# Final phase: layer-norm statistics, residual loads and stage order of the closing pipeline

A Trainium2 kernel in raw Bass, reviewed for correctness before it was run.

## The reference

~~~python
import numpy as np
import jax
import jax.numpy as jnp
def _softmax(x, axis=-1):
    return jax.nn.softmax(x, axis=axis)
def _gelu(x):
    return jax.nn.gelu(x, approximate=True)
def _silu(x):
    return jax.nn.silu(x)
def _sigmoid(x):
    return jax.nn.sigmoid(x)
def _layernorm(x, axis=-1, eps=1e-05):
    m = jnp.mean(x, axis=axis, keepdims=True)
    v = jnp.var(x, axis=axis, keepdims=True)
    return (x - m) / jnp.sqrt(v + eps)
def _scatter_add(tgt, idx, src, axis=0):
    return tgt.at[idx].add(src)
def _segment_sum(src, seg, n):
    return jax.ops.segment_sum(src, seg, n)
kernel_name = 'mk_seq_preln_d1_jaxref_r4_46ddff'
def setup_inputs(seed: int=0):
    np.random.seed(seed)
    _w = jnp.asarray
    def _L0_attn_setup():
        import jax, jax.numpy as jnp
        import numpy as np
        B, L, D, H = (1, 512, 256, 16)
        d = D // H
        def _forward(x, Wqkv_w, Wqkv_b, out_w, out_b, W_static, Lambda_raw, Gamma, gate_w1, gate_b1, gate_w2, gate_b2):
            Bb, Ll, Dm = x.shape
            Hh = Gamma.shape[0]
            dd = Dm // Hh
            scale = 1.0 / np.sqrt(dd)
            qkv = (x @ Wqkv_w + Wqkv_b).reshape(Bb, Ll, 3, Hh, dd)
            q = jnp.transpose(qkv[:, :, 0], (0, 2, 1, 3))
            k = jnp.transpose(qkv[:, :, 1], (0, 2, 1, 3))
            v = jnp.transpose(qkv[:, :, 2], (0, 2, 1, 3))
            scores = jnp.einsum('bhid,bhjd->bhij', q, k) * scale
            causal_mask = jnp.triu(jnp.full((Ll, Ll), -10000.0, dtype=scores.dtype), 1)
            attn = jax.nn.softmax(scores + causal_mask, axis=-1)
            y_softmax = jnp.einsum('bhij,bhjd->bhid', attn, v)
            retention = 1.0 - jax.nn.sigmoid(Lambda_raw)
            k_stp = k * scale
            def step(state, inp):
                q_t, k_t, v_t = inp
                hebbian = v_t[..., :, None] * k_t[..., None, :]
                state = retention * state + Gamma * hebbian
                y_t = jnp.einsum('bhij,bhj->bhi', W_static + state, q_t)
                return (state, y_t)
            state0 = jnp.zeros((Bb, Hh, dd, dd), x.dtype)
            qT = jnp.moveaxis(q, 2, 0)
            kT = jnp.moveaxis(k_stp, 2, 0)
            vT = jnp.moveaxis(v, 2, 0)
            _, ys = jax.lax.scan(step, state0, (qT, kT, vT))
            y_stp = jnp.moveaxis(ys, 0, 2)
            g = jax.nn.gelu(x @ gate_w1 + gate_b1, approximate=False)
            alpha = jax.nn.sigmoid(g @ gate_w2 + gate_b2)
            alpha = jnp.transpose(alpha, (0, 2, 1))[..., None]
            y = alpha * y_softmax + (1.0 - alpha) * y_stp
            y = jnp.transpose(y, (0, 2, 1, 3)).reshape(Bb, Ll, Dm)
            return y @ out_w + out_b
        key = jax.random.key(seed)
        ks = jax.random.split(key, 8)
        s = 1.0 / np.sqrt(D)
        return {'x': jax.random.normal(ks[0], (B, L, D), jnp.float32), 'Wqkv_w': jax.random.normal(ks[1], (D, 3 * D), jnp.float32) * s, 'Wqkv_b': jnp.zeros((3 * D,), jnp.float32), 'out_w': jax.random.normal(ks[2], (D, D), jnp.float32) * s, 'out_b': jnp.zeros((D,), jnp.float32), 'W_static': jnp.zeros((H, d, d), jnp.float32), 'Lambda_raw': jax.random.uniform(ks[3], (H, d, d), jnp.float32, -3.0, 3.0), 'Gamma': jax.random.uniform(ks[4], (H, d, d), jnp.float32, -0.5 / np.sqrt(d), 0.5 / np.sqrt(d)), 'gate_w1': jax.random.normal(ks[5], (D, D // 2), jnp.float32) * s, 'gate_b1': jnp.zeros((D // 2,), jnp.float32), 'gate_w2': jax.random.normal(ks[6], (D // 2, H), jnp.float32) * (1.0 / np.sqrt(D // 2)), 'gate_b2': jnp.zeros((H,), jnp.float32)}
    _L0_attn_in = _L0_attn_setup()
    def _L0_ffn_setup():
        import jax, jax.numpy as jnp
        import numpy as np
        FP8_MAX = 448.0
        def quant_fp8(x):
            amax = jnp.max(jnp.abs(x)).astype(jnp.float32)
            scale = jnp.minimum(FP8_MAX / jnp.maximum(amax, 1e-12), FP8_MAX)
            x_fp8 = jnp.clip(x * scale, -FP8_MAX, FP8_MAX).astype(jnp.float8_e4m3fn)
            return (x_fp8, 1.0 / scale)
        key = jax.random.key(seed)
        k1, k2, k3 = jax.random.split(key, 3)
        B, S, IN, OUT = (4, 2048, 256, 256)
        input = jax.random.normal(k1, (B, S, IN), dtype=jnp.float32)
        bound = 1.0 / np.sqrt(IN)
        weight = jax.random.uniform(k2, (OUT, IN), dtype=jnp.float32, minval=-bound, maxval=bound)
        bias = jax.random.uniform(k3, (OUT,), dtype=jnp.float32, minval=-bound, maxval=bound)
        return {'input': input, 'weight': weight, 'bias': bias}
    _L0_ffn_in = _L0_ffn_setup()
    _d = {'L0_attn_x': _L0_attn_in['x'], 'L0_attn_Wqkv_w': _L0_attn_in['Wqkv_w'], 'L0_attn_Wqkv_b': _L0_attn_in['Wqkv_b'], 'L0_attn_out_w': _L0_attn_in['out_w'], 'L0_attn_out_b': _L0_attn_in['out_b'], 'L0_attn_W_static': _L0_attn_in['W_static'], 'L0_attn_Lambda_raw': _L0_attn_in['Lambda_raw'], 'L0_attn_Gamma': _L0_attn_in['Gamma'], 'L0_attn_gate_w1': _L0_attn_in['gate_w1'], 'L0_attn_gate_b1': _L0_attn_in['gate_b1'], 'L0_attn_gate_w2': _L0_attn_in['gate_w2'], 'L0_attn_gate_b2': _L0_attn_in['gate_b2'], 'L0_ffn_weight': _L0_ffn_in['weight'], 'L0_ffn_bias': _L0_ffn_in['bias']}
    _x0 = _d['L0_attn_x']
    _d['L0_attn_x'] = jax.random.normal(jax.random.fold_in(jax.random.key(seed), 1), (1, 4096, 256), dtype=_x0.dtype)
    del _x0
    return _d
def reference(L0_attn_x, L0_attn_Wqkv_w, L0_attn_Wqkv_b, L0_attn_out_w, L0_attn_out_b, L0_attn_W_static, L0_attn_Lambda_raw, L0_attn_Gamma, L0_attn_gate_w1, L0_attn_gate_b1, L0_attn_gate_w2, L0_attn_gate_b2, L0_ffn_weight, L0_ffn_bias):
    def _L0_attn_ref(x, Wqkv_w, Wqkv_b, out_w, out_b, W_static, Lambda_raw, Gamma, gate_w1, gate_b1, gate_w2, gate_b2):
        import jax, jax.numpy as jnp
        import numpy as np
        B, L, D, H = (1, 512, 256, 16)
        d = D // H
        def _forward(x, Wqkv_w, Wqkv_b, out_w, out_b, W_static, Lambda_raw, Gamma, gate_w1, gate_b1, gate_w2, gate_b2):
            Bb, Ll, Dm = x.shape
            Hh = Gamma.shape[0]
            dd = Dm // Hh
            scale = 1.0 / np.sqrt(dd)
            qkv = (x @ Wqkv_w + Wqkv_b).reshape(Bb, Ll, 3, Hh, dd)
            q = jnp.transpose(qkv[:, :, 0], (0, 2, 1, 3))
            k = jnp.transpose(qkv[:, :, 1], (0, 2, 1, 3))
            v = jnp.transpose(qkv[:, :, 2], (0, 2, 1, 3))
            scores = jnp.einsum('bhid,bhjd->bhij', q, k) * scale
            causal_mask = jnp.triu(jnp.full((Ll, Ll), -10000.0, dtype=scores.dtype), 1)
            attn = jax.nn.softmax(scores + causal_mask, axis=-1)
            y_softmax = jnp.einsum('bhij,bhjd->bhid', attn, v)
            retention = 1.0 - jax.nn.sigmoid(Lambda_raw)
            k_stp = k * scale
            def step(state, inp):
                q_t, k_t, v_t = inp
                hebbian = v_t[..., :, None] * k_t[..., None, :]
                state = retention * state + Gamma * hebbian
                y_t = jnp.einsum('bhij,bhj->bhi', W_static + state, q_t)
                return (state, y_t)
            state0 = jnp.zeros((Bb, Hh, dd, dd), x.dtype)
            qT = jnp.moveaxis(q, 2, 0)
            kT = jnp.moveaxis(k_stp, 2, 0)
            vT = jnp.moveaxis(v, 2, 0)
            _, ys = jax.lax.scan(step, state0, (qT, kT, vT))
            y_stp = jnp.moveaxis(ys, 0, 2)
            g = jax.nn.gelu(x @ gate_w1 + gate_b1, approximate=False)
            alpha = jax.nn.sigmoid(g @ gate_w2 + gate_b2)
            alpha = jnp.transpose(alpha, (0, 2, 1))[..., None]
            y = alpha * y_softmax + (1.0 - alpha) * y_stp
            y = jnp.transpose(y, (0, 2, 1, 3)).reshape(Bb, Ll, Dm)
            return y @ out_w + out_b
        return _forward(x, Wqkv_w, Wqkv_b, out_w, out_b, W_static, Lambda_raw, Gamma, gate_w1, gate_b1, gate_w2, gate_b2)
    def _L0_ffn_ref(input, weight, bias):
        import jax, jax.numpy as jnp
        import numpy as np
        FP8_MAX = 448.0
        def quant_fp8(x):
            amax = jnp.max(jnp.abs(x)).astype(jnp.float32)
            scale = jnp.minimum(FP8_MAX / jnp.maximum(amax, 1e-12), FP8_MAX)
            x_fp8 = jnp.clip(x * scale, -FP8_MAX, FP8_MAX).astype(jnp.float8_e4m3fn)
            return (x_fp8, 1.0 / scale)
        prev_shape = input.shape
        x2d = input.reshape(-1, weight.shape[1])
        w_fp8, w_scale = quant_fp8(weight)
        x_fp8, x_scale = quant_fp8(x2d)
        acc = jnp.matmul(x_fp8.astype(jnp.float32), w_fp8.astype(jnp.float32).T)
        out2d = (acc * (x_scale * w_scale) + bias).astype(jnp.bfloat16)
        out = out2d.reshape(*prev_shape[:-1], weight.shape[0]).astype(input.dtype)
        return out
    x = L0_attn_x
    x = x + _L0_attn_ref(_layernorm(x, axis=-1), L0_attn_Wqkv_w, L0_attn_Wqkv_b, L0_attn_out_w, L0_attn_out_b, L0_attn_W_static, L0_attn_Lambda_raw, L0_attn_Gamma, L0_attn_gate_w1, L0_attn_gate_b1, L0_attn_gate_w2, L0_attn_gate_b2)
    x = x + _L0_ffn_ref(_layernorm(x, axis=-1), L0_ffn_weight, L0_ffn_bias)
    return x
_drawn_inputs = setup_inputs
def setup_inputs(seed=0):
    import zlib
    import numpy as np
    out = dict(_drawn_inputs(seed))
    spreads = {'L0_attn_Wqkv_b': (0.0, 0.1),
     'L0_attn_out_b': (0.0, 0.1),
     'L0_attn_W_static': (0.0, 0.1),
     'L0_attn_gate_b1': (0.0, 0.653),
     'L0_attn_gate_b2': (0.0, 0.567)}
    factors = {}
    for name, (base, spread) in spreads.items():
        noise = np.random.default_rng([zlib.crc32(name.encode()), seed]).standard_normal(out[name].shape)
        drawn = base * np.exp(spread * noise) if base else spread * noise
        out[name] = jnp.asarray(drawn.astype(out[name].dtype))
    for name, factor in factors.items():
        out[name] = (out[name] * factor).astype(out[name].dtype)
    return out
~~~

## The kernel before

This version passed the check below.

Parts that the change does not touch are left out, as marked.

~~~python
import struct
from contextlib import ExitStack
import concourse.bass as bass
from concourse import mybir
F32 = mybir.dt.float32
BF16 = mybir.dt.bfloat16
F16 = mybir.dt.float16
I32 = mybir.dt.int32
ALU = mybir.AluOpType
ACT = mybir.ActivationFunctionType
AX = mybir.AxisListType
P = 128
T, D, H = 4096, 256, 16
HD = D // H
CH = 512
NCH = T // CH
TPC = CH // P
NT = T // P
GH = 4
NG = H // GH
HALF = 2
HPH = H // HALF
GATE = D // 2
VW = 32
VN = HD + 1
SPLIT_Q = (0, 0, 1)
SPLIT_K = (0, 1, 0)
KS = len(SPLIT_Q) * HD
KR = KS + 2
SIDES = 2
SIDE = P // SIDES
PAIRS = GH // SIDES
GAIN = 64.0
SHIFT_UNIT = 2.0 ** 15
SHIFT_UNITS = struct.unpack("f", 2 * struct.pack("e", SHIFT_UNIT))[0]
X_GAIN = 2.0 ** 10
W_GAIN = 2.0 ** 13
SPLIT_PRODUCTS = ((0, 0), (0, 1), (1, 0))
SCALE = HD ** -0.5
SCORE_SCALE = SCALE / GAIN ** 2
MASKED = -10000.0 / SCORE_SCALE
EPS = 1e-5
# ... lines 43 to 45 left out
EXPONENT_BITS = 0x7F800000
ORDER = (3, 4, 5, 6, 7, 2, 1, 0)
FIRST = 5
FIRST_USERS = 3
LONG_END = 1 + max(s for s in range(NCH) if ORDER[s] >= FIRST)
KEY_TILES = tuple(TPC * (c + 1) for c in ORDER)
TILE_AT = tuple(sum(KEY_TILES[:s]) for s in range(NCH))
TILES = sum(KEY_TILES)
MAXES = tuple(GH * TPC * (c + 1) for c in ORDER)
MAX_AT = tuple(sum(MAXES[:s]) for s in range(NCH))
N_MAX = sum(MAXES)
ITEMS = [(s, n) for s in range(NCH) for n in range(MAXES[s])]
AHEAD = MAXES[0] + MAXES[1]
SHIFT_LEAD = 1
OUT_LEAD = 2
BLOCKS = CH // 4
PAIR = CH // 2
PLACES = 2
Q_PAD = CH + PLACES
UNITS = 64
SWEEP = 16
N_SWEEPS = UNITS // SWEEP
BATCH = 4
N_BATCHES = UNITS // BATCH
SWEEP_BATCHES = SWEEP // BATCH
BURST = 2 * BATCH
N_BURSTS = UNITS // BURST
SWEEP_BURSTS = SWEEP // BURST
STATES = 4
PERIOD = TILES // N_BATCHES
LAST_PERIOD = 8
SLOT_AT, V_AFTER, KQ_AFTER, LAG_AFTER = 4, 1, 1, 2
P_SLOTS = 3
V_LAG = 2
GATES_AT, PREFETCH_AT, PREFETCHED = 126, 130, 2
WHOLE = 2
S_BANKS = 3
M_BANKS = 4
O_BANK = S_BANKS + M_BANKS
O_SPARE, SPARE_FROM = S_BANKS, 5
PLAIN_TILE = "USSMMvSSMMw"
BURST_TILE = "USSMMRMMSSMMV"
SCAN_TILE = "USSRvSSMMw"
LAG_TILE = "USSMMVSSMMR"
ALL_BANKS = S_BANKS + M_BANKS
RING = 2 * BATCH
UNITS_PER_CHUNK = 7
STORES_PER_CHUNK = 16 * (3 + 2 + 1)
LOADS_PER_CHUNK = 16 * 2
N_SCALE = 6
N_WEIGHTS = 11
PAD = 1024
STACK_LOADS = SIDES * len(SPLIT_K)
SHIFTED = 16 * 2 * SIDES
FIRST_USE = {0: "first", 2: "long", 3: "rest"}
LOADS = {
# ... lines 102 to 114 left out
PAIRS_FIRST = MAXES[0] // SIDES
PAIRS_AT = {5: (3, 4, 5, 5), 6: (0, 0, 1, 2, 3, 4, 5), 7: (0, 0, 1, 2, 2, 3, 4, 4, 5)}
PROJ_BANK, FIRST_MAX_BANK, TAIL_MAX_BANK, ROWS_BANK = 2, 4, 0, 6
EARLY_PAIRS = {6: 1}
MAX_BANKS = (FIRST_MAX_BANK, TAIL_MAX_BANK)
EARLY = [name for name in LOADS if LOADS[name][2] < 0]
LATER = [name for name in LOADS if LOADS[name][2] >= 0]
# ... lines 122 to 130 left out
def recurrence_steps(last):
    period = LAST_PERIOD if last else PERIOD
    moves, slots = {}, {}
    def add(at, t, *step):
        at.setdefault(max(t, 0), []).append(step)
    for B in range(N_BATCHES):
        t = period * B + SLOT_AT
        if B % 2 == 1:
            add(slots, t, "burst", 0, B // 2)
        for k in range(BATCH):
            if not (last and B + 2 >= N_BATCHES):
                at, when = (slots, t) if B % 2 == 1 else (moves, t + 1 + k)
                add(at, when, "scale", 0, BATCH * (B + 2) + k)
            if not (last and B + 3 >= N_BATCHES):
                add(moves, t + V_AFTER + k, "v_load", 0, BATCH * (B + 3) + k)
        if not (last and B + 1 >= N_BATCHES):
            add(slots, t, "scan", 0, B + 1)
    if last:
        add(moves, GATES_AT, "gate_sums", 0, 0)
        add(moves, GATES_AT + 1, "gate_exp", 0, 0)
        add(moves, GATES_AT + 2, "gate_inverse", 0, 0)
        for n in range(PREFETCHED):
            add(moves, PREFETCH_AT, "prefetch", 0, n)
    for b in range(1, N_SWEEPS + (0 if last else 1)):
        add(moves, period * (SWEEP_BATCHES * b - 5) + SLOT_AT + KQ_AFTER, "kq_load", 0, b)
        add(slots, period * (SWEEP_BATCHES * b - 3) + SLOT_AT + LAG_AFTER, "lag", 0, b)
    return moves, slots
def first_steps():
    loads = [("load", 0, name, n) for name in EARLY for n in range(transfers(name))]
    steps = [("load_units", 0, 0)] + [x for x in loads if x[2] not in (f"q{ORDER[0]}", f"q{ORDER[1]}", "k_first")]
    release = None
    for s, n in ITEMS[:AHEAD]:
        if s > 0:
# ... lines 164 to 288 left out
FIRST_STEPS = first_steps()
# ... lines 290 to 293 left out
FIRST_TURNS, TURNS = turn_numbers(FIRST_STEPS), [turn_numbers(steps) for steps in STEPS]
TURNS_AT = [len(FIRST_TURNS) + sum(len(TURNS[n]) for n in range(group)) for group in range(NG)]
TURN_CREDIT = 2 * NCH
FIRST_LAGS = 1
STEP_LAGS = N_SWEEPS
FIRST_EMPTIED = emptied_before(FIRST_STEPS, {})[0]
# ... lines 300 to 303 left out
def preln_attention_ffn_kernel(nc, x, wqkv, bqkv, out_w, out_b, w_static, lam, gamma, gate_w1,
                               gate_b1, gate_w2, gate_b2, ffn_wt, ffn_b, out):
    ctx = ExitStack()
    with ctx:
        def sb(name, shape, dt=F32, where=ctx):
            return where.enter_context(nc.sbuf_tensor(name, shape, dt))
        def sem(name):
            return ctx.enter_context(nc.semaphore(name))
        PS = ctx.enter_context(nc.psum_tensor("PS", [P, 8, CH], F32))
        qk_parts = nc.dram_tensor("qk_parts", [2, 2 * D, T], F16).ap()
        qkv_t = nc.dram_tensor("qkv_t", [3 * D, T], F32).ap()
        v_rows = nc.dram_tensor("v_rows", [NG, P, NT, GH * VN], F32).ap()
        y_soft = nc.dram_tensor("y_soft", [T, D], F32).ap()
        y_stp_t = nc.dram_tensor("y_stp_t", [HALF, P, PAD + T], F32).ap()
# ... lines 318 to 344 left out
        stats_done, mv_done, rstd_done = sem("stats_done"), sem("mv_done"), sem("rstd_done")
        var_done, var2 = sem("var_done"), sem("var2")
        xn_ready = free_sem("xn_ready", 2)
        xnt_ready = free_sem("xnt_ready", 4)
# ... lines 349 to 378 left out
        carried, weighed = free_sem("carried", HALF * HD // BATCH), free_sem("weighed", 2 * BATCH)
        lag_products, lag_ready = sem("lag_products"), free_sem("lag_ready", 1)
        lag_emptied = free_sem("lag_emptied", STEP_LAGS)
        lag_weighted = free_sem("lag_weighted", 1)
        middle_scaled, middle_made = sem("middle_scaled"), free_sem("middle_made", 1)
        weights_peak = sem("weights_peak")
        gains_ready, weights_made = sem("gains_ready"), sem("weights_made")
        burst_done = free_sem("burst_done", 2)
        stp_stored = [free_sem(f"stp_stored{k}", 16) for k in range(2)]
        soft_loaded = [sem(f"soft_loaded{k}") for k in range(2)]
        x_again = [sem(f"x_again{k}") for k in range(2)]
        stp_turned, diff_made, diff_weighted = free_sem("stp_turned", 2), free_sem("diff_made", 2), sem("diff_weighted")
        xb_made, y_made, y_turned = free_sem("xb_made", 2), free_sem("y_made", 2), sem("y_turned")
        yt_evac, attn_ready, x1_made = free_sem("yt_evac", 2), free_sem("attn_ready", 2), free_sem("x1_made", 2)
        mean2, squares_made, rstd2, nmr2 = sem("mean2"), sem("squares_made"), sem("rstd2"), sem("nmr2")
        xn2_made, amax_made, amax_all = sem("xn2_made"), sem("amax_made"), sem("amax_all")
        scale_chain, peak_ready = sem("scale_chain"), sem("peak_ready")
        scaled_ahead, trial_made = sem("scaled_ahead"), sem("trial_made")
        scaled, exponent_done, magic_done = sem("scaled"), sem("exponent_done"), sem("magic_done")
        shifted, rounded, r_turned = sem("shifted"), free_sem("rounded", 2), free_sem("r_turned", 2)
        rt_evac, ffn_ready = free_sem("rt_evac", 2), free_sem("ffn_ready", 2)
        ffn_biased, ffn_turned, out_made = free_sem("ffn_biased", 2), free_sem("ffn_turned", 2), free_sem("out_made", 2)
        out_stored = [free_sem(f"out_stored{k}", 16) for k in range(2)]
        early = ctx.enter_context(ExitStack())
        Q_st = sb("Q_st", [P, NCH, PAIRS, CH], F16, where=early)
        K_first = sb("K_first", [P, PAIRS, FIRST * CH], F16, where=early)
        decay_x = sb("decay_x", [P, HALF * SWEEP_BATCHES, BATCH * (BLOCKS + 1)], where=early)
        sum_e = sb("sum_e", [P, HALF, HD, PLACES, VW], where=early)
        lag_sum = sb("lag_sum", [P, HALF, P], where=early)
        pmax = sb("pmax", [P, 2, GH * TPC, NCH], where=early)
        neg_max = sb("neg_max", [P, 2, GH * TPC], where=early)
# ... lines 410 to 416 left out
        def load_mixed(sp, n):
            sp.dma_start(soft[:, n % 2], soft_rows[:, ORDER[n]:ORDER[n] + 1]).then_inc(soft_loaded[n % 2], 16)
            sp.dma_start(stp[:, n % 2], y_stp_t[:, :, PAD + ORDER[n] * CH:PAD + (ORDER[n] + 1) * CH]
                         .rearrange("f p t -> p f t")).then_inc(soft_loaded[n % 2], 16)
        def load_residual(sp, n):
            sp.dma_start(xres[:, n % 2], x_rows[:, ORDER[n]:ORDER[n] + 1]).then_inc(x_again[n % 2], 16)
        pro = ExitStack()
        with pro:
# ... lines 425 to 448 left out
            rstd = sb("rstd", [P, TPC], where=pro)
            var_eps = sb("var_eps", [P, TPC], where=pro)
            xn_t = sb("xn_t", [P, 2, 2, HALF, CH], F16, where=pro)
            w_parts = sb("w_parts", [P, 2, HALF, 3 * D], F16, where=pro)
# ... lines 453 to 463 left out
            with nc.Block() as block:
# ... lines 465 to 536 left out
                def _(pool):
                    def power(c1):
                        pool.wait_ge(var_done, c1)
                        pool.tensor_tensor(rstd[:, :], var_eps[:, :], neg_half[:, :], ALU.pow).then_inc(rstd_done, 1)
                    def low_half(c):
                        pool.wait_ge(high_done, c + 1)
# ... lines 543 to 695 left out
                def _(act):
# ... lines 697 to 699 left out
                    for dst, src in [
# ... lines 701 to 709 left out
                        act.dma_start(dst, src).then_inc(weights_loaded, 16)
                    def columns(it, par):
                        for c in range(HALF):
                            act.wait_ge(xnt_ready, it * 4 + par * 2 + c + 5)
# ... lines 714 to 771 left out
                def _(dve):
                    def moments(it, par):
# ... lines 774 to 784 left out
                        dve.wait_ge(mv_done, c1)
                        dve.tensor_scalar(var_eps[:, :], mv[:, :, 1], EPS, None, ALU.add).then_inc(var_done, 1)
                    def normalise(it, par):
                        dve.wait_ge(rstd_done, it * 2 + par + 1)
                        dve.wait_ge(xnt_ready, it * 4 + par * 2 + 2)
# ... lines 790 to 819 left out
                    dve.wait_ge(peak_found, 3)
                    dve.tensor_scalar(w_unit[:, 0:1], w_unit[:, 2:3], 1e-30, None, ALU.max).then_inc(unit_ready, 1)
                    dve.wait_ge(unit_ready, 1)
                    dve.tensor_scalar(w_unit[:, 1:2].bitcast(I32), w_unit[:, 0:1].bitcast(I32), EXPONENT_BITS, None,
# ... lines 824 to 826 left out
                    dve.wait_ge(peak_found, 4)
                    dve.tensor_scalar(w_unit[:, 2:3], w_unit[:, 0:1], W_GAIN, None, ALU.mult).then_inc(unit_ready, 1)
                    dve.tensor_scalar(w_unit[:, 3:4], w_unit[:, 1:2], 1.0 / (W_GAIN * X_GAIN), None, ALU.mult)\
                        .then_inc(unit_ready, 1)
# ... lines 831 to 836 left out
                    dve.wait_ge(scales_ready, 3)
                    dve.tensor_scalar(bounds[:, :], bounds[:, :], 1e-30, None, ALU.max).then_inc(scales_ready, 1)
                    dve.wait_ge(scales_ready, 4)
                    dve.reciprocal(ratio[:, :], bounds[:, 0:HALF]).then_inc(scales_ready, 1)
# ... lines 841 to 847 left out
                    dve.wait_ge(bounds_ready, 4)
                    dve.tensor_scalar(chan_scale[:, 0:HALF], ratio[:, :], GAIN, None, ALU.mult).then_inc(bounds_ready, 1)
                    dve.reciprocal(chan_scale[:, HALF:4], ratio[:, :]).then_inc(bounds_ready, 1)
                    dve.wait_ge(bounds_ready, 6)
# ... lines 852 to 855 left out
                    dve.wait_ge(unit_ready, 4)
                    dve.tensor_scalar(chan_gain[:, :], chan_scale[:, :], w_unit[:, 3:4], None, ALU.mult).then_inc(scales_ready, 1)
                    low_weights(w_parts[:, 1, :, 2 * D:3 * D], wqkv_sb[:, :, 2 * D:3 * D], w_parts[:, 0, :, 2 * D:3 * D], 2)
                    low_weights(w1_parts[:, 1], w1_sb[:, :, :], w1_parts[:, 0], 3)
# ... lines 860 to 949 left out
        with att:
# ... lines 951 to 969 left out
            with nc.Block() as block:
# ... lines 971 to 1076 left out
                def _(pool):
                    def columns(B):
                        first = (B // SWEEP_BATCHES % HALF) * HD + B % SWEEP_BATCHES * BATCH
                        return slice(first, first + BATCH)
# ... lines 1081 to 1098 left out
                    def block_sums(g, B):
                        n1 = g * N_BATCHES + B + 1
                        own = sums[:, B % 2]
                        for k in range(0, BATCH, 2):
                            slot = BATCH * (B % 2) + k
                            pool.wait_ge(u_scaled, g * UNITS + BATCH * B + k + 2)
                            pool.tensor_tensor(pairs[:, B % 2, k:k + 2], pairs[:, B % 2, k:k + 2],
                                               v_exp[:, slot:slot + 2, 1:CH:2], ALU.add).then_inc(pair_made, 1)
                        pool.wait_ge(carried, n1)
                        pool.sem_inc(beats, 1)
                        pool.tensor_copy(own[:, :, 0], carry[:, columns(B)]).then_inc(sums_made, 1)
                        pool.wait_ge(pair_made, n1 * 2)
                        pool.sem_inc(beats, 1)
                        pool.tensor_tensor(own[:, :, 1:], pairs[:, B % 2, :, 0:PAIR:2],
                                           decay[:, 1, columns(B)].unsqueeze(2).broadcast_to([P, BATCH, BLOCKS]), ALU.mult)\
                            .then_inc(quad_scaled, 1)
                        pool.wait_ge(quad_scaled, n1)
                        pool.tensor_tensor(own[:, :, 1:], own[:, :, 1:], pairs[:, B % 2, :, 1:PAIR:2], ALU.add)\
                            .then_inc(sums_made, 1)
                    def weigh(g, B):
                        n1 = g * N_BATCHES + B + 1
                        own = odd[:, B % 2]
                        whole, middle = own[:, :, 0:2 * BLOCKS:2], own[:, :, 1:2 * BLOCKS:2]
                        pool.wait_ge(scanned, n1)
                        pool.sem_inc(beats, 1)
                        pool.tensor_copy(carry[:, columns(B)], own[:, :, 2 * BLOCKS]).then_inc(carried, 1)
                        pool.tensor_tensor(middle, whole,
                                           decay[:, 1, columns(B)].unsqueeze(2).broadcast_to([P, BATCH, BLOCKS]), ALU.mult)\
                            .then_inc(middle_scaled, 1)
                        pool.wait_ge(middle_scaled, n1)
                        pool.tensor_tensor(middle, middle, pairs[:, B % 2, :, 0:PAIR:2], ALU.add).then_inc(middle_made, 1)
                        pool.wait_ge(burst_done, g * N_BURSTS + B // 2 + 1)
                        pool.wait_ge(middle_made, n1 + 1)
                        q = q_rows[:, B // SWEEP_BATCHES % 2].rearrange("p (c e) -> p c e", e=PLACES)
                        for k in range(BATCH):
                            pool.tensor_tensor(state[:, B % STATES, k].rearrange("p (c e) -> p c e", e=PLACES),
                                               own[:, k, 0:PAIR + 1].unsqueeze(2).broadcast_to([P, PAIR + 1, PLACES]), q,
                                               ALU.mult).then_inc(weighed, 1)
                    def group_batches(g, last):
# ... lines 1138 to 1163 left out
                def _(pe):
# ... lines 1165 to 1187 left out
                    def wait_emptied(group, before, turns_before):
                        if before is None:
                            return
                        kind, n = before
# ... lines 1192 to 1241 left out
                    def burst(g, n, bank):
# ... lines 1243 to 1257 left out
                        for k in range(BATCH):
                            for e, q in groups:
                                own = state[:, (2 * n + q) % STATES, k]
                                mm = pe.matmul(rows(e, q), sum_e[:, half, first + q * BATCH + k, e, :],
                                               own[:, 1 + e:1 + e + PLACES * (PAIR - 1) + 1:PLACES],
                                               start=False, stop=(k == BATCH - 1))
                        mm.then_inc(burst_done, 1)
# ... lines 1265 to 1300 left out
                def _(act):
                    def walk(group, steps):
                        for step in steps:
# ... lines 1304 to 1311 left out
                            elif kind == "scale":
                                col = (s // SWEEP % HALF) * HD + s % SWEEP
                                B = s // BATCH
# ... lines 1315 to 1340 left out
                def _(dve):
                    def walk(group, steps):
                        for step in steps:
# ... lines 1344 to 1358 left out
                            elif kind == "shift_split":
                                dve.wait_ge(shift_turned, g * NCH + s + 1)
                                dve.wait_ge(shift_loaded[s % 2], g * (SHIFTED * NCH // 2) + SHIFTED * (s // 2 + 1))
                                turned = PS[0:GH * TPC, step[3], 0:P]
                                dve.tensor_scalar(shift[:, s % 2, 0, :], turned, 1.0 / SHIFT_UNIT, None, ALU.mult)\
                                    .then_inc(shift_high, 1)
                                dve.wait_ge(shift_high, g * NCH + s + 1)
# ... lines 1366 to 1378 left out
                            elif kind == "gate_sums":
                                dve.tensor_tensor(z[:, :, :], z[:, :, :], b2_sb[:, :].unsqueeze(1).broadcast_to([P, NT, H]), ALU.add)\
                                    .then_inc(gate_chain, 1)
                            elif kind == "gate_inverse":
                                dve.wait_ge(gate_exp, 1)
                                dve.tensor_scalar(alpha[:, :, :], alpha[:, :, :], 1.0, None, ALU.add).then_inc(gate_chain, 1)
                                dve.wait_ge(gate_chain, 2)
                                dve.reciprocal(alpha[:, :, :], alpha[:, :, :]).then_inc(gate_chain, 1)
                            elif kind == "scan":
# ... lines 1388 to 1390 left out
                                dve.tensor_tensor_scan(odd[:, s % 2].rearrange("p u (x e) -> p (u x) e", e=2)[:, :, 0],
                                                       decay_x[:, s % (HALF * SWEEP_BATCHES), :],
                                                       sums[:, s % 2].rearrange("p u x -> p (u x)"), 0.0, ALU.mult, ALU.add)\
                                    .then_inc(scanned, 1)
                    dve.sem_inc(begun, 1)
                    dve.memset(PS[:, O_BANK, :], 0.0).then_inc(ones_ready, 1)
                    walk(0, FIRST_STEPS)
                    for group in range(NG):
                        walk(group, STEPS[group])
        fin = ExitStack()
        with fin:
            x1 = sb("x1", [P, NT, D], where=fin)
            xn2 = sb("xn2", [P, NT, D], where=fin)
            xb = sb("xb", [P, 2, TPC, D], where=fin)
            diff = sb("diff", [P, 2, TPC, D], where=fin)
            y = sb("y", [P, 2, TPC, D], where=fin)
            y_t = sb("y_t", [P, 2, HALF, CH], where=fin)
            sums_x = sb("sums_x", [P, 2 * TPC], where=fin)
            squares = sb("squares", [P, 2 * TPC], where=fin)
            rstd = sb("rstd2", [P, 2 * TPC], where=fin)
            var_eps = sb("var_eps2", [P, 2 * TPC], where=fin)
            neg_mean = sb("neg_mean", [P, 2 * TPC], where=fin)
            nmr = sb("nmr2", [P, 2 * TPC], where=fin)
            amax = sb("amax", [P, NCH], where=fin)
            small = sb("small", [P, 8], where=fin)
            trial = sb("trial", [P, TPC], where=fin)
            peaks = sb("peaks", [P, P], where=fin)
            scl = sb("scl", [P, 2, TPC * D], where=fin)
            magic = sb("magic", [P, 2, TPC * D], where=fin)
            moved = sb("moved", [P, 2, TPC * D], where=fin)
            r_bf = sb("r_bf", [P, 2, TPC, D], BF16, where=fin)
            r_t = sb("r_t", [P, 2, HALF, CH], BF16, where=fin)
            ffn_t = sb("ffn_t", [P, 2, HALF, CH], BF16, where=fin)
            o_f = sb("o_f", [P, 2, TPC, D], where=fin)
            out_rows = out.rearrange("(n b p e) d -> p n b (e d)", p=P, b=2, e=PLACES)
            def tiles(it, par):
                return bass.ds(it * (2 * TPC) + par * TPC, TPC)
            def unrolled(*stages):
                for k in range(NCH + max(lag for lag, _ in stages)):
                    for lag, stage in stages:
# ... lines 1431 to 1438 left out
                            stage(it + (par - lag) // 2, (par - lag) % 2)
                for k in range(peeled):
                    step(k // 2, k % 2, False)
                with engine.Fori(peeled // 2, NCH // 2) as it:
                    step(it, 0, True)
                    step(it, 1, True)
                for k in range(NCH, NCH + depth):
                    step(k // 2, k % 2, False)
            with nc.Block() as block:
                @block.sync
                def _(sp):
                    for n in range(PREFETCHED, NCH):
                        sp.wait_ge(diff_made, n + 1)
                        sp.wait_ge(stp_turned, n + 1)
                        load_mixed(sp, n)
                        sp.wait_ge(xb_made, n + 1)
                        load_residual(sp, n)
                    for n in range(NCH):
                        sp.wait_ge(out_made, n + 3)
                        sp.dma_start(out_rows[:, ORDER[n]:ORDER[n] + 1], o_f[:, n % 2]).then_inc(out_stored[n % 2], 16)
                    for par in range(2):
                        sp.wait_ge(out_stored[par], 16 * (NCH // 2 + 1))
                @block.gpsimd
                def _(pool):
                    def weigh(it, par):
                        pool.wait_ge(gate_chain, 3)
                        pool.wait_ge(diff_made, it * 2 + par + 3)
                        pool.tensor_tensor(diff[:, par].rearrange("p j (h v) -> p j h v", h=H),
                                           diff[:, par].rearrange("p j (h v) -> p j h v", h=H),
                                           alpha[:, ORDER[it * 2 + par] * TPC:(ORDER[it * 2 + par] + 1) * TPC, :].unsqueeze(3).broadcast_to([P, TPC, H, HD]),
                                           ALU.mult).then_inc(diff_weighted, 1)
                    def power(it, par):
                        pool.wait_ge(var2, it * 2 + par + 1)
                        own = slice(par * TPC, (par + 1) * TPC)
                        pool.tensor_tensor(rstd[:, own], var_eps[:, own], neg_half[:, :], ALU.pow).then_inc(rstd2, 1)
                        pool.wait_ge(rstd2, it * 2 + par + 1)
                        pool.tensor_tensor(nmr[:, own], neg_mean[:, own], rstd[:, own], ALU.mult).then_inc(nmr2, 1)
                    def residual(it, par):
                        pool.wait_ge(x_again[par], it * 16 + 16)
                        pool.wait_ge(x1_made, it * 2 + par + 1)
                        pool.tensor_tensor(xb[:, par], xres[:, par],
                                           outb_sb[:, :].unsqueeze(1).broadcast_to([P, TPC, D]), ALU.add)\
                            .then_inc(xb_made, 1)
                    unrolled((0, weigh), (1, residual), (3, power))
                    pool.tensor_scalar(trial[:, :], neg_half[:, :], neg_half[:, 0:1], FP8_MAX, ALU.mult, ALU.min)\
                        .then_inc(trial_made, 1)
# ... lines 1485 to 1550 left out
                def _(act):
                    def columns(it, par):
                        act.wait_ge(y_turned, it * 2 + par + 1)
                        act.wait_ge(attn_ready, it * 2 + par + 1)
                        for c in range(HALF):
                            act.activation(y_t[:, par, c, :], PS[:, 4 + c, :], ACT.Identity).then_inc(yt_evac, 1)
                    def deviate(it, par):
                        act.wait_ge(mean2, it * 2 + par + 1)
                        for j in range(TPC):
                            n = par * TPC + j
                            row = bass.ds(it * (2 * TPC) + par * TPC + j, 1)
                            ins = act.activation(xn2[:, row, :], x1[:, row, :], ACT.Square,
                                                 bias=neg_mean[:, n:n + 1], accum_out=squares[:, n:n + 1])
                        ins.then_inc(squares_made, 1)
                    def normalise(it, par):
                        act.wait_ge(nmr2, it * 2 + par + 1)
                        for j in range(TPC):
                            row = bass.ds(it * (2 * TPC) + par * TPC + j, 1)
                            ins = act.activation(xn2[:, row, :], x1[:, row, :], ACT.Identity,
                                                 bias=nmr[:, par * TPC + j:par * TPC + j + 1],
                                                 scale=rstd[:, par * TPC + j:par * TPC + j + 1])
                        ins.then_inc(xn2_made, 1)
                    unrolled((1, columns), (3, normalise), (2, deviate))
                    def rounded_columns(it, par):
                        act.wait_ge(r_turned, it * 2 + par + 3)
                        act.wait_ge(ffn_ready, it * 2 + par + 1)
                        act.activation(r_t[:, par].rearrange("p c t -> p (c t)"), PS[:, par, :].bitcast(BF16),
                                       ACT.Identity).then_inc(rt_evac, 1)
                    def dequantise(it, par):
                        act.wait_ge(ffn_ready, it * 2 + par + 3)
                        act.wait_ge(ffn_turned, it * 2 + par + 1)
                        for f in range(HALF):
                            ins = act.activation(ffn_t[:, par, f, :], PS[:, 2 + 2 * par + f, :], ACT.Identity,
                                                 bias=ffnb_sb[:, f:f + 1], scale=small[:, 6:7])
                        ins.then_inc(ffn_biased, 1)
                    act.wait_ge(scale_chain, N_SCALE)
                    pipeline(act, (0, rounded_columns), (0, dequantise))
                @block.vector
                def _(dve):
                    def by_head(rows):
                        return rows.rearrange("p j (h i) -> p j h i", h=HPH)
                    def recurrence(par, half):
                        return PS[:, 2 * par + half, :].rearrange("p (j i h) -> p j h i", j=TPC, i=HD)
                    def difference(it, par):
                        dve.wait_ge(stp_turned, it * 2 + par + 3)
                        for f in range(HALF):
                            cols = slice(f * P, (f + 1) * P)
                            ins = dve.tensor_tensor(by_head(diff[:, par, :, cols]), recurrence(par, f),
                                                    by_head(soft[:, par, :, cols]), ALU.subtract)
                        ins.then_inc(diff_made, 1)
                    def merge(it, par):
                        dve.wait_ge(diff_weighted, it * 2 + par + 1)
                        for f in range(HALF):
                            cols = slice(f * P, (f + 1) * P)
                            ins = dve.tensor_tensor(by_head(y[:, par, :, cols]), recurrence(par, f),
                                                    by_head(diff[:, par, :, cols]), ALU.subtract)
                        ins.then_inc(y_made, 1)
                    def add_attention(it, par):
                        dve.wait_ge(attn_ready, it * 2 + par + 3)
                        dve.wait_ge(xb_made, it * 2 + par + 3)
                        for j in range(TPC):
                            row = bass.ds(it * (2 * TPC) + par * TPC + j, 1)
                            ins = dve.scalar_tensor_tensor(out=x1[:, row, :].rearrange("p a n -> p (a n)"),
                                                           in0=PS[:, 6 + j // 2, (j % 2) * D:(j % 2 + 1) * D], scalar=1.0,
                                                           in1=xb[:, par, j, :], op0=ALU.mult, op1=ALU.add,
                                                           accum_out=sums_x[:, par * TPC + j:par * TPC + j + 1])
                        ins.then_inc(x1_made, 1)
                        dve.wait_ge(x1_made, it * 2 + par + 3)
                        own = slice(par * TPC, (par + 1) * TPC)
                        dve.tensor_scalar(neg_mean[:, own], sums_x[:, own], -1.0 / D, None, ALU.mult).then_inc(mean2, 1)
                    def variance(it, par):
                        dve.wait_ge(squares_made, it * 2 + par + 1)
                        own = slice(par * TPC, (par + 1) * TPC)
                        dve.tensor_scalar(var_eps[:, own], squares[:, own], 1.0 / D, EPS, ALU.mult, ALU.add).then_inc(var2, 1)
                    def largest(it, par):
                        dve.wait_ge(xn2_made, it * 2 + par + 1)
                        dve.tensor_reduce(amax[:, bass.ds(it * 2 + par, 1)],
                                          xn2[:, tiles(it, par), :].rearrange("p j n -> p (j n)"), AX.X, ALU.max,
                                          apply_absolute_value=True).then_inc(amax_made, 1)
                    unrolled((0, difference), (1, merge), (4, largest), (3, variance), (2, add_attention))
                    dve.wait_ge(amax_made, NCH)
                    dve.tensor_reduce(small[:, 0:1], amax[:, :], AX.X, ALU.max).then_inc(peak_ready, 1)
                    dve.wait_ge(peak_ready, 1)
                    dve.tensor_copy(peaks[:, :], small[:, 0:1].broadcast_to([P, P])).then_inc(peak_ready, 1)
                    n_scale = 0
                    def link(ins):
                        nonlocal n_scale
                        n_scale += 1
                        ins.then_inc(scale_chain, 1)
                        dve.wait_ge(scale_chain, n_scale)
                    dve.wait_ge(amax_all, 1)
                    link(dve.tensor_reduce(small[:, 1:2], PS[:, 4, 0:P], AX.X, ALU.max))
                    link(dve.tensor_scalar(small[:, 2:3], small[:, 1:2], 1e-12, None, ALU.max))
                    link(dve.reciprocal(small[:, 3:4], small[:, 2:3]))
                    link(dve.tensor_scalar(small[:, 4:5], small[:, 3:4], FP8_MAX, FP8_MAX, ALU.mult, ALU.min))
                    link(dve.reciprocal(small[:, 5:6], small[:, 4:5]))
                    link(dve.tensor_tensor(small[:, 6:7], small[:, 5:6], w_step[:, :], ALU.mult))
                    def quantise(it, par):
# ... lines 1649 to 1653 left out
                        else:
                            dve.wait_ge(scaled_ahead, n1 - 2)
                            dve.sem_inc(beats, 1)
                        dve.tensor_scalar(magic[:, par].bitcast(I32), scl[:, par].bitcast(I32), EXPONENT_BITS, None,
                                          ALU.bitwise_and).then_inc(exponent_done, 1)
                        dve.wait_ge(exponent_done, n1)
# ... lines 1660 to 1662 left out
                        dve.scalar_tensor_tensor(out=moved[:, par], in0=scl[:, par], scalar=-FP8_MAX, in1=magic[:, par],
                                                 op0=ALU.max, op1=ALU.add).then_inc(shifted, 1)
                        dve.wait_ge(shifted, n1)
                        dve.wait_ge(r_turned, n1)
                        dve.tensor_tensor(r_bf[:, par].rearrange("p j n -> p (j n)"), moved[:, par], magic[:, par],
                                          ALU.subtract).then_inc(rounded, 1)
                    def add_ffn(it, par):
                        dve.wait_ge(ffn_turned, it * 2 + par + 3)
                        dve.wait_ge(out_stored[par], it * 16 + 16)
                        dve.tensor_tensor(o_f[:, par], x1[:, tiles(it, par), :],
                                          PS[:, 6 + par, :].bitcast(BF16).rearrange("p (j n) -> p j n", n=D), ALU.add)\
                            .then_inc(out_made, 1)
                    pipeline(dve, (0, quantise), (2, add_ffn))
def kernel(L0_attn_x, L0_attn_Wqkv_w, L0_attn_Wqkv_b, L0_attn_out_w, L0_attn_out_b, L0_attn_W_static,
# ... lines 1677 to 1701 left out
    args = {n: nc.dram_tensor(n, a.shape, F32, kind="ExternalInput").ap() for n, a in inputs.items()}
    out = nc.dram_tensor("out", [T, D], F32, kind="ExternalOutput").ap()
# ... lines 1704 to 1707 left out
~~~

## The change

The change loosens the software pipeline of the last phase. On SP each residual load now follows the next mixed load, on ScalarE `deviate` runs ahead of `normalise`, and VectorE's `largest` moves back one stage, so that no engine holds up the next chunk. The two small statistics ops become `scalar_tensor_tensor` against constant rows of ones and of epsilon, which replaces two fp32 `tensor_scalar` ops that can take the SBUF port pair shared with GpSimd. An explicit wait on `nmr2` takes over the ordering that the old place of `largest` gave to `neg_mean`.

~~~diff
--- before.py
+++ after.py
@@ -390,8 +390,9 @@
         stp_turned, diff_made, diff_weighted = free_sem("stp_turned", 2), free_sem("diff_made", 2), sem("diff_weighted")
         xb_made, y_made, y_turned = free_sem("xb_made", 2), free_sem("y_made", 2), sem("y_turned")
         yt_evac, attn_ready, x1_made = free_sem("yt_evac", 2), free_sem("attn_ready", 2), free_sem("x1_made", 2)
         mean2, squares_made, rstd2, nmr2 = sem("mean2"), sem("squares_made"), sem("rstd2"), sem("nmr2")
+        rows_set = sem("rows_set")
         xn2_made, amax_made, amax_all = sem("xn2_made"), sem("amax_made"), sem("amax_all")
         scale_chain, peak_ready = sem("scale_chain"), sem("peak_ready")
         scaled_ahead, trial_made = sem("scaled_ahead"), sem("trial_made")
         scaled, exponent_done, magic_done = sem("scaled"), sem("exponent_done"), sem("magic_done")
@@ -1406,8 +1407,10 @@
             y = sb("y", [P, 2, TPC, D], where=fin)
             y_t = sb("y_t", [P, 2, HALF, CH], where=fin)
             sums_x = sb("sums_x", [P, 2 * TPC], where=fin)
             squares = sb("squares", [P, 2 * TPC], where=fin)
+            ones_row = sb("ones_row", [P, TPC], where=fin)
+            eps_row = sb("eps_row", [P, TPC], where=fin)
             rstd = sb("rstd2", [P, 2 * TPC], where=fin)
             var_eps = sb("var_eps2", [P, 2 * TPC], where=fin)
             neg_mean = sb("neg_mean", [P, 2 * TPC], where=fin)
             nmr = sb("nmr2", [P, 2 * TPC], where=fin)
@@ -1450,10 +1453,13 @@
                     for n in range(PREFETCHED, NCH):
                         sp.wait_ge(diff_made, n + 1)
                         sp.wait_ge(stp_turned, n + 1)
                         load_mixed(sp, n)
-                        sp.wait_ge(xb_made, n + 1)
-                        load_residual(sp, n)
+                        if n > PREFETCHED:
+                            sp.wait_ge(xb_made, n)
+                            load_residual(sp, n - 1)
+                    sp.wait_ge(xb_made, NCH)
+                    load_residual(sp, NCH - 1)
                     for n in range(NCH):
                         sp.wait_ge(out_made, n + 3)
                         sp.dma_start(out_rows[:, ORDER[n]:ORDER[n] + 1], o_f[:, n % 2]).then_inc(out_stored[n % 2], 16)
                     for par in range(2):
@@ -1569,9 +1575,9 @@
                             ins = act.activation(xn2[:, row, :], x1[:, row, :], ACT.Identity,
                                                  bias=nmr[:, par * TPC + j:par * TPC + j + 1],
                                                  scale=rstd[:, par * TPC + j:par * TPC + j + 1])
                         ins.then_inc(xn2_made, 1)
-                    unrolled((1, columns), (3, normalise), (2, deviate))
+                    unrolled((1, columns), (2, deviate), (3, normalise))
                     def rounded_columns(it, par):
                         act.wait_ge(r_turned, it * 2 + par + 3)
                         act.wait_ge(ffn_ready, it * 2 + par + 1)
                         act.activation(r_t[:, par].rearrange("p c t -> p (c t)"), PS[:, par, :].bitcast(BF16),
@@ -1586,8 +1592,11 @@
                     act.wait_ge(scale_chain, N_SCALE)
                     pipeline(act, (0, rounded_columns), (0, dequantise))
                 @block.vector
                 def _(dve):
+                    dve.memset(ones_row[:, :], 1.0).then_inc(rows_set, 1)
+                    dve.memset(eps_row[:, :], EPS).then_inc(rows_set, 1)
+                    dve.wait_ge(rows_set, 2)
                     def by_head(rows):
                         return rows.rearrange("p j (h i) -> p j h i", h=HPH)
                     def recurrence(par, half):
                         return PS[:, 2 * par + half, :].rearrange("p (j i h) -> p j h i", j=TPC, i=HD)
@@ -1615,20 +1624,24 @@
                                                            in1=xb[:, par, j, :], op0=ALU.mult, op1=ALU.add,
                                                            accum_out=sums_x[:, par * TPC + j:par * TPC + j + 1])
                         ins.then_inc(x1_made, 1)
                         dve.wait_ge(x1_made, it * 2 + par + 3)
+                        if it:
+                            dve.wait_ge(nmr2, it * 2 + par - 1)
                         own = slice(par * TPC, (par + 1) * TPC)
-                        dve.tensor_scalar(neg_mean[:, own], sums_x[:, own], -1.0 / D, None, ALU.mult).then_inc(mean2, 1)
+                        dve.scalar_tensor_tensor(out=neg_mean[:, own], in0=sums_x[:, own], scalar=-1.0 / D, in1=ones_row[:, :],
+                                                 op0=ALU.mult, op1=ALU.mult).then_inc(mean2, 1)
                     def variance(it, par):
                         dve.wait_ge(squares_made, it * 2 + par + 1)
                         own = slice(par * TPC, (par + 1) * TPC)
-                        dve.tensor_scalar(var_eps[:, own], squares[:, own], 1.0 / D, EPS, ALU.mult, ALU.add).then_inc(var2, 1)
+                        dve.scalar_tensor_tensor(out=var_eps[:, own], in0=squares[:, own], scalar=1.0 / D, in1=eps_row[:, :],
+                                                 op0=ALU.mult, op1=ALU.add).then_inc(var2, 1)
                     def largest(it, par):
                         dve.wait_ge(xn2_made, it * 2 + par + 1)
                         dve.tensor_reduce(amax[:, bass.ds(it * 2 + par, 1)],
                                           xn2[:, tiles(it, par), :].rearrange("p j n -> p (j n)"), AX.X, ALU.max,
                                           apply_absolute_value=True).then_inc(amax_made, 1)
-                    unrolled((0, difference), (1, merge), (4, largest), (3, variance), (2, add_attention))
+                    unrolled((0, difference), (1, merge), (5, largest), (3, variance), (2, add_attention))
                     dve.wait_ge(amax_made, NCH)
                     dve.tensor_reduce(small[:, 0:1], amax[:, :], AX.X, ALU.max).then_inc(peak_ready, 1)
                     dve.wait_ge(peak_ready, 1)
                     dve.tensor_copy(peaks[:, :], small[:, 0:1].broadcast_to([P, P])).then_inc(peak_ready, 1)
~~~

## The check

The check is the build for the chip, then a run in the instruction-level simulator with its race detector on. The run must end, and the outputs must be finite and agree with the reference within bounds. The ways it can end:

A. it passes
B. a data race: two accesses to the same memory (SBUF, PSUM or DRAM) that nothing orders, a PSUM bank conflict among them
C. a semaphore race: a wait that different increments can meet, or an increment or clear that is not ordered with a wait and can change what the wait sees
D. deadlock or hang: instructions wait on each other for ever, whether the build finds the cycle, the simulator stops, or the run times out
E. NaN or inf turns up in an output or on the way
F. wrong values: finite, but they differ from the reference by more than the check allows
G. a read of memory that was never written or still holds another tile's data, or an access out of bounds
H. the build refuses the kernel: no space, an operand or instruction that the hardware rules do not allow, or a check of the builder such as low-precision accumulation
I. the chip stops the program with an error

## The review, before the run

Chunk n = it*2+par. A `free_sem` is read as starting at its second argument, which the old waits confirm.

**`neg_mean`, the riskiest place.** DVE writes it in `add_attention(n)`. ACT reads it in `deviate(n-2)` and Pool in `power(n-2)`. With lag 4, `largest(n-2)` stood before `add_attention(n)` in one DVE step and its `xn2_made` wait covered both readers. With lag 5 only `largest(n-3)` stands there, so that cover is gone.
- The new `dve.wait_ge(nmr2, it * 2 + par - 1)` asks for n-1 increments, so `power(n-2)` has finished its multiply.
- `power(n-2)` waited for `var2`, which follows `squares_made`, so `deviate(n-2)` has finished too.
- `if it:` skips n = 0 and 1, which overwrite nothing. `it` is a Python int here, since `weigh` indexes `ORDER` with it under the same `unrolled`.

**Other two-slot buffers, looking for the same lost cover.**
- `rstd`, `nmr`: `power(n+2)` needs `var2` ≥ n+3. At DVE step n+5 `largest(n)` precedes `variance(n+2)`, and its `xn2_made` ≥ n+1 wait means `normalise(n)` has read both. At lag 6 this would fail; at 5 it holds.
- `var_eps`: `variance(n+2)` follows `deviate(n+2)`, hence `mean2` of n+2, hence `nmr2` ≥ n+1, so `power(n)` has read it.
- `squares`: `deviate(n+2)` waits for that same `mean2`, which is behind `power(n)` and so behind `variance(n)`.
- `sums_x`: it is written before the new wait, so that wait does not help. `variance(n+1)`, earlier in the same step, waits for `deviate(n+1)`, hence `mean2` ≥ n+2, so the read for chunk n is done.
- `xn2`: `normalise(n)` overwrites the squares through the chain `nmr2`, `var2`, `squares_made`. Rows are not reused across chunks.

**Residual loads.** Old load m waited for `xb_made` ≥ m+1. In the loop m = n-1 waits for n, which is equal. n = 3..7 gives loads 2..6 and the tail gives load 7 with `xb_made` ≥ 8, so 2..7 are all issued once. `x_again[par]` has one load in flight: load m needs `residual(m-2)`, which already waited for that count.

**Deadlock.**
- `residual(m)` needs load m, issued after `load_mixed(m+1)`, which needs `difference(m-1)` and the transposes of m-1. All are earlier work.
- `load_mixed(k)` is now behind `residual(k-4)` rather than `residual(k-3)`, which is looser.
- At DVE step k, `add_attention(k-2)` waits for `power(k-4)` at Pool step k-1. That follows `weigh(k-1)` and `residual(k-2)`, both already needed by `merge(k-1)` and the `xb_made` wait.
- ACT step k: `deviate(k-2)` needs `variance(k-3)`, served by `deviate(k-3)` at step k-1, and `largest(k-5)`, served by `normalise(k-5)` at step k-2. Nothing needs `normalise(k-3)` first.
- `unrolled` runs NCH plus the maximum lag, so all eight `largest` calls happen before `amax_made` ≥ 8.

**PSUM.** No bank user or its semaphores change. Banks 6 and 7 are still released by `x1_made`, which fires before the new wait.

**Constants and numerics.** Both rows are memset over 128 partitions, and DVE waits for `rows_set` ≥ 2 before any use. `sums_x * (-1/D) * 1` and `squares / D + EPS` equal the old results. All operands are [P, 4] fp32 starting at partition 0, so no quadrant mismatch arises.

**Build.** The rows cost 16 bytes per partition each. The visible `fin` tensors come to about 140 KiB, and the persistent ones seem to leave room. One more semaphore counts against the 256 on the core, of which some are reserved; the full list is hidden.

**Least trust.** The unguarded memsets at the head of the last DVE block write space that the `att` phase owned. They rely on the block boundary ordering the engines. The `att` block already opens with an unguarded `dve.memset(PS[:, O_BANK, :], 0.0)` after the prologue, so the kernel seems to depend on that ordering already. The last loads from `y_soft` carry no wait on a store in this block, which implies the stores finished before it.

Chances: A 0.88, B 0.05, C 0.01, D 0.02, E 0.005, F 0.01, G 0.005, H 0.015, I 0.005.
Forecast: A

## The result

The version passed the check.

## An earlier try

An earlier version of this change failed with a data race:

~~~text
RaceCondition: Single-core race (core 0)
WRITE(neg_mean) without proper synchronization with prior op READ(neg_mean) which is Pool instruction #1130, but this WRITE is only synchronized with Pool instructions through #1128.
Prior Instruction I-30476 :  PL TensorTensor wait:S[rstd2]>=1 out=[dt.float32@nmr2_set:[[8, 128], [1, 4]]] in=[dt.float32@neg_mean_set:[[8, 128], [1, 4]], dt.float32@rstd2_set:[[8, 128], [1, 4]]] op=AluOpType.mult  update:S[nmr2]++1
Current Instruction I-31043 : DVE TensorScalarPtr wait:S[x1_made]>=5 out=[dt.float32@neg_mean_set:[[8, 128], [1, 4]]] in=[dt.float32@sums_x_set:[[8, 128], [1, 4]], -0.00390625, dt.float32@ones_row_set:[[4, 128], [1, 4]]] op0=AluOpType.mult reverse0=False op1=AluOpType.mult reverse1=False apply_transpose=False is_tensor_scalar_addr=False is_scalar_tensor_tensor=True is_tensor_tensor_scan=False negate_second_output=False  update:S[mean2]++1
~~~

From that version to this one:

~~~diff
--- before.py
+++ after.py
@@ -1619,18 +1619,20 @@
                         dve.wait_ge(xb_made, it * 2 + par + 3)
                         for j in range(TPC):
                             row = bass.ds(it * (2 * TPC) + par * TPC + j, 1)
                             ins = dve.scalar_tensor_tensor(out=x1[:, row, :].rearrange("p a n -> p (a n)"),
                                                            in0=PS[:, 6 + j // 2, (j % 2) * D:(j % 2 + 1) * D], scalar=1.0,
                                                            in1=xb[:, par, j, :], op0=ALU.mult, op1=ALU.add,
                                                            accum_out=sums_x[:, par * TPC + j:par * TPC + j + 1])
                         ins.then_inc(x1_made, 1)
                         dve.wait_ge(x1_made, it * 2 + par + 3)
+                        if it:
+                            dve.wait_ge(nmr2, it * 2 + par - 1)
                         own = slice(par * TPC, (par + 1) * TPC)
                         dve.scalar_tensor_tensor(out=neg_mean[:, own], in0=sums_x[:, own], scalar=-1.0 / D, in1=ones_row[:, :],
                                                  op0=ALU.mult, op1=ALU.mult).then_inc(mean2, 1)
                     def variance(it, par):
                         dve.wait_ge(squares_made, it * 2 + par + 1)
                         own = slice(par * TPC, (par + 1) * TPC)
                         dve.scalar_tensor_tensor(out=var_eps[:, own], in0=squares[:, own], scalar=1.0 / D, in1=eps_row[:, :],
                                                  op0=ALU.mult, op1=ALU.add).then_inc(var2, 1)
                     def largest(it, par):
~~~

## Which parts matter

Each of these was run through the same check:

- the change without its part at lines 1454 to 1573 (from `sp.wait_ge(xb_made, n + 1)`) of the kernel before: passed the check
- the change without its part at lines 1590 to 1590 (from `def by_head(rows):`) of the kernel before: read memory that it had not written, or went out of bounds ("RuntimeError: Attempt to read data for sbuf tensor ones_row (id: 96) accessed memory that's potentially conflicting with /   - sums (line 309, ")
- the change without its part at lines 1619 to 1620 (from `own = slice(par * TPC, (par + 1) * TPC)`) of the kernel before: failed with a data race ("RaceCondition: Single-core race (core 0) / WRITE(neg_mean) without proper synchronization with prior op READ(neg_mean) which is Pool instruction #1130, but this WRITE is only synchronized with Pool instructions through #1128. / Prior Instruction I-30476 :  PL TensorTensor wait:S[rstd2]>=1 out=[dt.float32@nmr2_set:[[8, 128], [1, 4]]] in=[dt.float32@neg_mean_set:[[8, 128], [1, 4]], dt.float32@rstd2_set:[[8, 128], [1, 4]]] op=AluOpType.mult  update:S[nmr2]++1")

## Why

**`neg_mean` is where the order was at risk.** Write n for `it*2+par`. The tensor has two chunk slots, so `add_attention(n)` overwrites the one that `power(n-2)` reads on Pool in `nmr[:, own]`. At DVE step n+2 the stages run in list order.

With lag 4, `largest(n-2)` came before `add_attention(n)`. Its `xn2_made` wait implied `normalise(n-2)`, hence `nmr2`, hence that Pool read. With lag 5 only `largest(n-3)` stands there.

The old ScalarE order gave a second cover. `variance(n-1)`, in the same DVE step, waits for `deviate(n-1)`. With `(3, normalise), (2, deviate)`, `normalise(n-2)` preceded that `deviate` at ScalarE step n+1. The new order `(2, deviate), (3, normalise)` puts it after. By this reading, both moves together removed the order.

**The earlier try fits this count.** Its read waits for `S[rstd2]>=1`, which is n = 0. Its write waits for `S[x1_made]>=5`, which is `it * 2 + par + 3` at n = 2.

The wait of DVE that still reached furthest on Pool was `dve.wait_ge(xb_made, it * 2 + par + 3)`. At n = 2 it is met by `residual(2)`, at Pool step 3. `power(0)` follows in that step with two instructions, the pow and then the multiply. This agrees with "through #1128" against #1130.

**What restores the order.** `dve.wait_ge(nmr2, it * 2 + par - 1)` asks for 1 at n = 2, so the multiply of `power(0)` has ended. In general it asks for n-1 increments, through `power(n-2)`. `if it:` skips the two chunks that overwrite nothing.

Two runs decide it:
- The earlier try lacked only this wait and raced.
- The run without the part at lines 1619 to 1620 had neither the wait nor the new instruction form, and raced on the same tensor and read.

So the form of the arithmetic is not the cause.

The wait does not deadlock. `power(n-2)` needs `variance(n-2)`, which DVE runs at step n+1, before `add_attention(n)` at step n+2. Asking for n+1 would have required `power(n)`, which depends on the `mean2` still to come from this write. That slip was not run.

**`var_eps`** is covered by the same wait, though not by it alone: `largest(n)` and its `xn2_made` wait also stand before `variance(n+2)` in one DVE step. `variance(n+2)` runs a step after `add_attention(n+2)`, which waited for `nmr2` ≥ n+1, so `power(n)` has read its slot.

**The constant rows.** `dve.wait_ge(rows_set, 2)` follows both memsets. Without that part the simulator refused the read of `ones_row`, "potentially conflicting with" `sums`. The row therefore reuses bytes of a tensor of the previous phase, and the memsets are what make them valid. The full version passes with the race detector on, so the memsets are ordered after the old users. Which instruction gives that order is not shown.

**Residual loads and ScalarE order.** Load m = n-1 waits for `xb_made` ≥ n, the old value m+1. The loop issues loads 2 to 6 and the tail issues 7. The run without this part, which also restores the old ScalarE order, passed. These moves are therefore not needed for correctness beside the wait.

**Not settled.** No run has lag 5 with the old ScalarE order and no `nmr2` wait, nor the new ScalarE order with lag 4 and no wait. That either would pass is reasoning from the code. No timing is shown.

## On a chip

The pass shows order and values in the simulator, not speed. The Trainium skill's SBUF page says a VectorE instruction with two SBUF inputs contends with a GpSimd instruction that reads SBUF, so the new `scalar_tensor_tensor` forms may still meet Pool there. Nothing shown ran on a chip.

## The review in hindsight

The forecast was right. The deciding step was finding that `largest(n-3)` no longer covers the `neg_mean` slot, and counting that `dve.wait_ge(nmr2, it * 2 + par - 1)` reaches `power(n-2)`. The earlier try fails exactly where that wait is missing. The memset rows were named as least trusted, and the `ones_row` run confirms that this row reuses bytes of the earlier phase.

One statement was incomplete and one was wrong. "With lag 5 only `largest(n-3)` stands there, so that cover is gone" is true of that cover but leaves out a second one. In the old ScalarE order `normalise(n-2)` preceded `deviate(n-1)`, so the `squares_made` wait in `variance(n-1)` gave the same cover. The swap in `unrolled` on ScalarE removed that one.

"At lag 6 this would fail", said of `rstd` and `nmr`, overlooked program order on ScalarE. `deviate(n+2)` runs at step n+4, after `normalise(n)` at step n+3. The `squares_made` wait before `variance(n+2)` therefore already puts those reads first. That case was not run. Neither slip touched the verdict.

## What to carry to other kernels

When pipeline stages are moved, list each buffer whose reuse was protected because some other stage stood earlier in the step, and check every engine whose order changed. A wait on a semaphore does not by itself cover instructions that follow the incrementing one on its engine: here `xb_made` stopped two Pool instructions short of the read. Check that the overwrite waits, directly or through a chain, on every reader of the slot's old contents, with the count taken back by the number of slots. Constants placed in reused memory need their own write, ordered after the old users, and a wait before the first read.
